# A change to a kernel

A Trainium2 kernel in raw Bass. Each change is traced through the code before it is run; then its result is given, and at the end why.

## The inputs

The reference program's inputs, by name, type and shape:

~~~text
x: float32 [16, 128, 256]
ctx_2048: float32 [16, 128, 256]
g_xattn: float32 [2]
g_ffn: float32 [2]
L0_xattn_time_decay: float32 [256]
L0_xattn_time_first: float32 [256]
L0_ffn_W_q: float32 [256, 128]
L0_ffn_keys: float32 [2, 64, 64]
L0_ffn_down_embed: float32 [512, 256]
L0_ffn_up_embed: float32 [512, 256]
L0_ffn_gate_w: float32 [256, 1024]
L0_ffn_up_w: float32 [256, 1024]
L0_ffn_down_w: float32 [1024, 256]
L1_xattn_Wq: float32 [256, 256]
L1_xattn_Wg: float32 [256, 256]
L1_xattn_bg: float32 [256]
L1_xattn_Wkv: float32 [512, 256]
L1_xattn_Wo: float32 [256, 256]
L1_ffn_expert_bias: float32 [8]
L1_ffn_gate_w: float32 [8, 256]
L1_ffn_w1: float32 [8, 128, 256]
L1_ffn_w2: float32 [8, 256, 128]
L1_ffn_w3: float32 [8, 128, 256]
L1_ffn_sw1: float32 [128, 256]
L1_ffn_sw2: float32 [256, 128]
L1_ffn_sw3: float32 [128, 256]
~~~

## The kernel

This version passes the check below. Parts that the changes do not touch are left out, as marked.

~~~python
from contextlib import ExitStack
import concourse.bass as bass
from concourse import mybir
ALU = mybir.AluOpType
ACT = mybir.ActivationFunctionType
F32 = mybir.dt.float32
F32R = mybir.dt.float32r
BF16 = mybir.dt.bfloat16
U32 = mybir.dt.uint32
AX_X = mybir.AxisListType.X
P = 128
NSEQ = 16
D = 256
C = D // P
GT = 4
GN = GT * P
NG = NSEQ // GT
NK = 64
TOPK = 8
NEXP = 512
EC = NEXP // P
HEADS = 16
HD = D // HEADS
HC = HEADS // C
KVW = P + HC
IC = 1024 // P
NE = 8
LN_EPS = 1e-5
Z_EPS = 1e-6
U_MOST = 60.0
LOWEST = -3.0e38
BANKS = 6
FIRST_MAINS = 3
GROUPS = [range(FIRST_MAINS), range(FIRST_MAINS, NG)]
TILES = NG * GT
def most_blocks(tiles):
    return (2 * P * tiles + NE * (P - 1)) // P
GROUP_BLOCKS = [most_blocks(len(mains) * GT) for mains in GROUPS]
GROUP_PAIRS = [(n + 1) // 2 for n in GROUP_BLOCKS]
PAIRS = sum(GROUP_PAIRS)
SENDS = 8
RESULTS = 6
ROW = D + 1
OUT_ROWS = 2 * P * TILES
LATER = KVW + TOPK * TOPK + C + (2 + C) * NE + TOPK + C * P + 4 * NK + NE * GT + GT + max(GROUP_BLOCKS) + P + 2 * TILES
PAD = P + 1
MAIN_FIRST = [0, 4, 8, 12]
WKV_FIRST = [0, 8, 4, 12]
MLP_UNITS = IC + EC
LAG = 3
RING = LAG + 1
UP = 2 * D
PEER_UP = D
UPS = IC * UP + EC * PEER_UP
def block_cols(w):
    return PEER_UP if w >= IC else UP
def block_at(w):
    return min(w, IC) * UP + max(w - IC, 0) * PEER_UP
def group_of(main):
    return 0 if main < FIRST_MAINS else 1
def pair_of(n):
    return (0, n) if n < GROUP_PAIRS[0] else (1, n - GROUP_PAIRS[0])
def pair_blocks(n):
    grp, i = pair_of(n)
    return min(2, GROUP_BLOCKS[grp] - 2 * i)
def steps(text):
    out = []
    for item in text.split(","):
        kind, g, *which = item.split()
        out += [(kind, int(g), int(part)) for part in which]
    return out
START = """wkv_in 0 0, setup 0 0, wkv_in 0 1, wkv_in 1 0, wkv_in 0 2, split 0 0, wkv_out 0 0, wkv_in 1 1, wkv_out 0 1, wkv_in 1 2,
    wkv_out 0 2 3, split 0 1, kv 0 0, wkv_out 0 4 5, kv 0 1, wkv_out 1 0, wkv_out 0 6 7, x_stats 0 0, wkv_out 1 1, mlp_in 0 0 1,
    wkv_out 1 2, mlp_in 0 2, wkv_out 1 3 4"""
PLAN = {
    ("mlp", 0): {
        1: "wkv_out 1 5, casts 0 0",
        2: "wkv_out 1 6 7, x_stats 1 0, kv 0 2",
        3: "route_in 0 1, kv 0 3, route_in 0 2, kv 0 4, route 0 0, wkv_in 2 0",
        4: "route 0 1, wkv_in 2 1, route 0 2 3, wkv_in 2 2",
        5: "route 0 4 5 6",
        6: "route 0 7 8, wkv_out 2 0",
        7: "wkv_out 2 1",
        8: "peer_in 0 0, wkv_out 2 2 3",
        9: "wkv_out 2 4 5, kv 1 0",
        10: "wkv_out 2 6 7, x_stats 2 0, kv 1 1",
        11: "mlp_in 1 0, kv 1 2",
        12: "mlp_in 1 1",
        13: "mlp 0 14 15, mlp_in 1 2, route_in 1 1 2",
    },
    ("mlp", 1): {
        1: "mlp_out 0 0, kv 1 3 4, route 1 0, kv 2 0",
        2: "route 1 1 2 3, kv 2 1",
        3: "route 1 4, wkv_in 3 0, kv 2 2",
        4: "route 1 5, wkv_in 3 1, kv 2 3",
        5: "wkv_in 3 2, route 1 6 7, kv 2 4",
        6: "route 1 8, wkv_out 3 0 1",
        7: "wkv_out 3 2 3",
        8: "peer_in 1 0, wkv_out 3 4 5",
        9: "kv 3 0",
        10: "wkv_out 3 6 7, x_stats 3 0, kv 3 1",
        11: "kv 3 2 3, mlp_in 2 0",
        12: "kv 3 4, clear 0 0, mlp_in 2 1",
        13: "mlp_in 2 2, route_in 2 1, mlp 1 14 15, route_in 2 2, route_in 3 1 2, qg 0 0 1",
    },
    ("mlp", 2): {
        1: "mlp_out 1 0, attn_in 0 0, route 2 0, route 3 0",
        2: "attn_in 0 1, route 2 1 2, route 3 1",
        3: "attn_in 0 2, route 2 3 4",
        4: "attn 0 0 1 2 3, route 2 5",
        5: "attn 0 4 5 6 7, route 2 6",
        6: "attn_in 1 0, attn 0 8, route 2 7 8",
        7: "attn 0 9 10, attn_in 1 1",
        8: "attn_in 1 2, peer_in 2 0, moe_in 0 0",
        9: "attn 1 0 1 2 3, moe_in 0 1, route 3 2",
        10: "attn 1 4 5 6 7, mlp_in 3 0",
        11: "moe_in 0 2, route 3 3",
        12: "moe 0 0 1, attn 1 8, mlp_in 3 1",
        13: "attn 1 9 10, mlp_in 3 2, moe_in 1 0, mlp 2 14 15, moe_in 1 1",
    },
    ("mlp", 3): {
        1: "mlp_out 2 0, attn_in 2 0, moe_in 1 2, route 3 4",
        2: "attn_in 2 1, moe 1 0 1, route 3 5",
        3: "attn_in 2 2, place 0 0 1 2",
# ... lines 125 to 127 left out
        7: "attn 2 9, place 1 0 1 2",
        8: "attn 2 10, peer_in 3 0, moe_in 2 0, rows 1 4 5, send 1 4 5",
        9: "moe_in 2 1, rows 1 6, send 1 6",
        10: "moe_in 2 2, rows 1 7, send 1 7",
        11: "moe 2 0 1, place 2 0 1 2",
        12: "rows 2 8 9 10, send 2 8 9 10",
        13: "mlp 3 14 15, rows 2 11, send 2 11, load 0 0 1 2",
    },
}
LAST = """mlp_out 3 0, attn_in 3 0, shared 0 0 1, shared 1 0, shared 2 0, attn_in 3 1, shared 1 1, shared 2 1,
# ... lines 138 to 142 left out
SCHED = steps(START)
for f in range(NG):
    for part in range(1, MLP_UNITS + 2):
        SCHED.append(("mlp", f, part))
        if f == 0 and 1 <= part <= MLP_UNITS - 2:
            SCHED.append(("split", 0, part + 1))
        if f == NG - 1 and LAG + 2 <= part < LAG + 2 + IC:
            SCHED.append(("expert", 0, part - LAG - 2))
        if part in PLAN[("mlp", f)]:
            SCHED += steps(PLAN[("mlp", f)][part])
SCHED += steps(LAST)
APPLY = {"wkv_in": 1, "route_in": 1, "attn_in": 1, "moe_in": 1, "mlp_in": 0}
TRANSPOSE = {kind: part + 1 for kind, part in APPLY.items()}
DEN_SCALE = {(0, 0): 0, (0, 1): 1, (1, 0): 0, (1, 1): 2}
NORM_ACT = {("wkv_in", 1), ("mlp_in", 0)}
XN_ORDER = {s[:2]: n for n, s in enumerate(s for s in SCHED if APPLY.get(s[0]) == s[2])}
SPLIT_ORDER = {s: n for n, s in enumerate(s for s in XN_ORDER if s[0] == "mlp_in")}
STATS = ("wkv_in", "x_stats", "attn_in", "moe_in")
STATS_ORDER = {s[:2]: n for n, s in enumerate(s for s in SCHED if s[0] in STATS and s[2] == 0)}
XN_COUNT = {s: sum(1 for r, m in XN_ORDER.items() if m <= n and (r in NORM_ACT) == (s in NORM_ACT))
            for s, n in XN_ORDER.items()}
ALL_UNITS = [("mlp", f, u) for f in range(NG) for u in range(MLP_UNITS)]
ROUTE_TURN = {s[1]: n for n, s in enumerate(s for s in SCHED if s[0] == "route" and s[2] == 2)}
HID_TURN = {s: n + 1 for n, s in enumerate(s for s in ALL_UNITS if s[2] >= IC)}
def wkv_seqs(g):
    return [WKV_FIRST[g] + t for t in range(GT)]
def route_seqs(g):
    return [2 * g, 2 * g + 1, 2 * g + 8, 2 * g + 9]
def main_seqs(f):
    return [MAIN_FIRST[f] + t for t in range(GT)]
def build(nc, io):
    with ExitStack() as ctx:
        def sb(name, shape, dt=F32):
            return ctx.enter_context(nc.sbuf_tensor(name, shape, dt))
        def sem(name):
            return ctx.enter_context(nc.semaphore(name))
        ring = [ctx.enter_context(nc.psum_tensor(f"ring{k}", [P, GN], F32)) for k in range(BANKS)]
        acc = [ctx.enter_context(nc.psum_tensor(f"acc{k}", [P, 2, D], F32)) for k in range(2)]
# ... lines 181 to 190 left out
        def const(width):
            at[0] += width
            return later[:, at[0] - width:at[0]]
# ... lines 194 to 209 left out
        with nc.sbuf_tensor("ax_l", [P, C, GN], F32R) as ax_l:
# ... lines 211 to 216 left out
        with nc.sbuf_tensor("qg_h", [P, C, UP], F32R) as qg_h:
# ... lines 218 to 222 left out
        with nc.sbuf_tensor("qg_l", [P, C, UP], F32R) as qg_l:
# ... lines 224 to 264 left out
        with nc.sbuf_tensor("ax_h", [P, C, GN], F32R) as ax_h:
# ... lines 266 to 268 left out
        act_s = [sb(f"act_s{k}", [P, GN]) for k in range(RING)]
        host_s = sb("host_s", [P, 2, GN])
# ... lines 271 to 307 left out
        with nc.sbuf_tensor("up_h", [P, UPS], F32R) as up_h:
            pass
        up_e = sb("up_e", [P, UPS])
        w_down = sb("w_down", [P, MLP_UNITS, D])
        x_rows = [nc.dram_tensor(f"x_rows{grp}", (n * P, ROW), F32, kind="Internal").ap()
                  for grp, n in enumerate(GROUP_BLOCKS)]
        y_rows = nc.dram_tensor("y_rows", (OUT_ROWS, D), F32, kind="Internal").ap()
# ... lines 315 to 322 left out
        x_blocks = [main_b_words[:, k * 2 * ROW:(k + 1) * 2 * ROW].rearrange("p (j d) -> p j d", j=2) for k in range(4)]
        x_block_t = [act_s[k][:, :].rearrange("p (c n) -> p c n", c=C) for k in range(2)]
        y_blocks = [act_s[2], act_s[3], v_t[0], v_t[1]] + [
            kv_sum[:, MAIN_FIRST[g] + 2:MAIN_FIRST[g] + GT, :].rearrange("p b m -> p (b m)")[:, 0:GN] for g in (1, 2)]
        hid_blocks = [rows[:, :, :].rearrange("p r n -> p (r n)") for rows in (pairs, pair_rep)]
# ... lines 328 to 351 left out
        xn_scaled = sem("xn_scaled")
        rstd_made = sem("rstd_made")
        high_ready = sem("high_ready")
        ev_ready = sem("ev_ready")
        first_values = sem("first_values")
        scanned = sem("scanned")
        own_scaled = sem("own_scaled")
        past_added = sem("past_added")
        recip_ready = sem("recip_ready")
        den_scaled = sem("den_scaled")
        den_ready = sem("den_ready")
        y_ready = sem("y_ready")
        k_ready = sem("k_ready")
        diff_ready = sem("diff_ready")
        exp_ready = sem("exp_ready")
        routes_ready = sem("routes_ready")
        exps_high = sem("exps_high")
        hid_ready = sem("hid_ready")
        down_done = sem("down_done")
        acc_free = sem("acc_free")
        gate_ready = sem("gate_ready")
        chosen_ready = sem("chosen_ready")
        shared_ready = sem("shared_ready")
        slots_ready = sem("slots_ready")
        owners_ready = sem("owners_ready")
        rows_scaled = sem("rows_scaled")
        rows_cleared = sem("rows_cleared")
        row_sent = [sem(f"row_sent{k}") for k in range(SENDS)]
        blocks_loaded = [sem(f"blocks_loaded{k}") for k in range(4)]
        home_ready = sem("home_ready")
        block_silu = sem("block_silu")
        y_sent = [sem(f"y_sent{k}") for k in range(RESULTS)]
        y_back = [sem(f"y_back{q}") for q in range(2 * FIRST_MAINS)]
        y_added = sem("y_added")
        tile_back = [sem(f"tile_back{t}") for t in range(GT)]
        zeros_ready = sem("zeros_ready")
        shared_loaded = sem("shared_loaded")
# ... lines 389 to 396 left out
        def block_source(w):
            return io["w_mlp"][w] if w < IC else io["w_peer"][w - IC]
        place = {}
        last_xt_read = {}
        def full(eng, key):
            k, n = place[key]
            eng.wait_ge(bank_full[k], n)
            return ring[k]
        def freed(eng, key):
            k, n = place[key]
            eng.wait_ge(bank_free[k], n)
        def weigh_values(eng, g, c):
            ee_a, v = ee_a_of[g], v_of[g]
            eng.wait_ge(ctx_loaded[g], 16 * C)
            freed(eng, (("wkv_in", g), "T", c))
            va = ee_a[c][:, :, :].rearrange("p s (t j) -> p s t j", t=GT)[:, :, :, 1:]
            return eng.tensor_tensor(va[:, 0], va[:, 1], v[c][:, :].rearrange("p (t j) -> p t j", t=GT), ALU.mult)
        def by_token(words):
            return words.rearrange("p (t j) -> p t j", t=GT)[:, :, 1:]
        def past_of(g, c, s):
            return ee_b_of[g][c][:, s, :].rearrange("p (t j) -> p t j", t=GT)[:, :, 0:P]
        def add_past(eng, g, c, s):
            own = by_token(ee_a_of[g][c][:, s, :])
            return eng.scalar_tensor_tensor(own, own, own_weight[:, c:c + 1], past_of(g, c, s), ALU.mult, ALU.add)
        def last_stats(step, seqs):
            if step in STATS_ORDER:
                return STATS_ORDER[step]
            return max(STATS_ORDER[("x_stats", g)] for g in range(NG) if set(seqs) & set(wkv_seqs(g)))
        def step_seqs(step):
            return (main_seqs(step[1]) if step[0] in ("mlp_in", "attn_in", "moe_in") else
                    route_seqs(step[1]) if step[0] == "route_in" else wkv_seqs(step[1]))
        def shifted(step):
            return any(last_stats(s, step_seqs(s)) == STATS_ORDER[step] or
                       s[0] != "wkv_in" and step[0] == "x_stats" and set(step_seqs(s)) & set(wkv_seqs(step[1]))
                       for s in NORM_ACT)
        def free_sem(key):
            return bank_free[place[key][0]]
        def unit_of(f, u):
            return f * MLP_UNITS + u
        def hidden_made(eng, n):
            kind, f, u = ALL_UNITS[n]
            if ALL_UNITS[n] in HID_TURN:
                eng.wait_ge(hid_ready, HID_TURN[ALL_UNITS[n]])
            else:
                freed(eng, ((kind, f), "B", u))
        def sent(eng, grp):
            for k in range(SENDS):
                done = sum(1 for g in range(GROUPS[grp][-1] + 1) for n in range(2 * GT) if (g * 2 * GT + n) % SENDS == k)
                eng.wait_ge(row_sent[k], 16 * done)
        def y_done(eng, n):
            for k in range(RESULTS):
                blocks = sum(pair_blocks(m) for m in range(k, n, RESULTS))
                if blocks:
                    eng.wait_ge(y_sent[k], 16 * blocks)
        def fetch_tile(eng, t):
            y_done(eng, PAIRS)
            if t >= 2:
                eng.wait_ge(y_added, 1)
            rows = slice(((NG - 1) * GT + t) * 2 * P, ((NG - 1) * GT + t + 1) * 2 * P)
            eng.dma_start(tile_homes[t // 2][:, t % 2, :, :],
                          y_rows[rows].rearrange("(a p) d -> p a d", p=P)).then_inc(tile_back[t], 16)
        def by_seq(words):
            return words.rearrange("p (a j h) -> p a h j", a=2, h=2)
        def halves(words):
            return words.rearrange("p (a h j) -> p a h j", a=2, h=2)
        def load_rows(eng, g, b):
            eng.dma_start(x_nat[:, b:b + 2, :], io["x"][b:b + 2].rearrange("b p d -> p b d")).then_inc(x_loaded[g], 16)
        def xt_wait(eng, n):
            if n > 0:
                k, turn = place[last_xt_read[n - 1]]
                eng.wait_ge(bank_full[k], turn)
# ... lines 468 to 472 left out
        def _(pe):
            uses = [0]
            def open_bank(key):
                k, n = uses[0] % BANKS, uses[0] // BANKS + 1
                uses[0] += 1
                place[key] = (k, n)
                if n > 1:
                    pe.wait_ge(bank_free[k], n - 1)
                return ring[k]
            def close_bank(key, last):
                last.then_inc(bank_full[place[key][0]], 1)
            def transpose_xn(step):
                n = XN_ORDER[step]
                pe.wait_ge(xn_scaled if step in NORM_ACT else xn_ready, XN_COUNT[step])
                for c in range(C):
                    key = (step, "T", c)
                    bank = open_bank(key)
                    for t in range(GT):
                        last = pe.transpose(bank[:, t * P:(t + 1) * P], xn[n % 2][:, t, c * P:(c + 1) * P], ident)
                    close_bank(key, last)
            def three_pass(out, wh, wl, xh, xl, first, final):
                pe.matmul(out, wl, xh, start=first, stop=False, skip_group_check=True)
                pe.matmul(out, wh, xl, start=False, stop=False, skip_group_check=True)
                return pe.matmul(out, wh, xh, start=False, stop=final, skip_group_check=True)
            def block_up(step, name, u, place_of):
                key = (step, name, u)
                bank = open_bank(key)
                first = block_at(u)
                for c in range(C):
                    cols = slice(first + place_of(c) * P, first + (place_of(c) + 1) * P)
                    last = three_pass(bank[:, :], up_h[:, cols], up_l[:, cols], xt_h[:, c, :], xt_l[:, c, :],
                                      c == 0, c == C - 1)
                close_bank(key, last)
                return key
            def down(f, u):
                n = unit_of(f, u)
                if u == 0 and f > 0:
                    pe.wait_ge(acc_free, 2 * f)
                hidden_made(pe, n)
                final = u == MLP_UNITS - 1
                for t in range(GT):
                    tok = slice(t * P, (t + 1) * P)
                    last = pe.matmul(acc[t // 2][:, t % 2, :], act_s[n % RING][:, tok], w_down[:, u, :],
                                     start=u == 0 and t % 2 == 0, stop=final, skip_group_check=True)
                last.then_inc(down_done, 1)
            def shared_down(step, g):
                pe.wait_ge(shared_ready, g + 1)
                for p in range(2):
                    key = (step, "S", p)
                    bank = open_bank(key)
                    for t in range(2):
                        tok = slice((2 * p + t) * P, (2 * p + t + 1) * P)
                        last = pe.matmul(bank[:, t * D:(t + 1) * D], hid_shared[g][:, tok], w_shared_down, start=t == 0,
                                         stop=True, skip_group_check=True)
                    close_bank(key, last)
            def transpose_blocks(n):
                pe.wait_ge(blocks_loaded[n % 4], 16 * (n // 4 + 1))
                key = (("blk", n), "T")
                bank = open_bank(key)
                for c in range(C):
                    for j in range(pair_blocks(n)):
                        last = pe.transpose(bank[:, (c * 2 + j) * P:(c * 2 + j + 1) * P],
                                            x_blocks[n % 4][:, j, c * P:(c + 1) * P], ident)
                close_bank(key, last)
            def block_expert(n, j):
                grp, i = pair_of(n)
                return pe.value_load(block_e[0:1, grp, 2 * i + j:2 * i + j + 1], min_val=0, max_val=NE - 1)
            def block_ups(n, experts):
                freed(pe, (("blk", n), "T"))
                key = (("blk", n), "U")
                bank = open_bank(key)
                for j, e in enumerate(experts):
                    for c in range(C):
                        last = pe.matmul(bank[:, j * 2 * P:(j + 1) * 2 * P], x_block_t[n % 2][:, c, j * P:(j + 1) * P],
                                         up_e[:, bass.ds(e * UP + c * 2 * P, 2 * P)], start=c == 0, stop=c == C - 1)
                close_bank(key, last)
            def transpose_hidden(n):
                freed(pe, (("blk", n), "U"))
                key = (("blk", n), "H")
                bank = open_bank(key)
                for j in range(pair_blocks(n)):
                    last = pe.transpose(bank[:, j * P:(j + 1) * P], hid_blocks[n % 2][:, j * P:(j + 1) * P], ident)
                close_bank(key, last)
            def block_downs(n, experts):
                freed(pe, (("blk", n), "H"))
                key = (("blk", n), "D")
                bank = open_bank(key)
                for j, e in enumerate(experts):
                    last = pe.matmul(bank[:, j * D:(j + 1) * D], hid_block_t[n % 2][:, j * P:(j + 1) * P],
                                     w_down[:, bass.ds(e, 1), :].rearrange("p u d -> p (u d)"), start=True, stop=True)
                close_bank(key, last)
            def spread(step, name, k):
                key = (step, name)
                bank = open_bank(key)
                pe.matmul(bank[:, :], sel_exps[:, k, :], exps_t_l[:, :], start=True, stop=False)
                last = pe.matmul(bank[:, :], sel_exps[:, k, :], exps_t_h[:, :], start=False, stop=True)
                close_bank(key, last)
# ... lines 570 to 572 left out
            def once(name, sem, n):
                if name not in first_use:
                    first_use.add(name)
                    pe.wait_ge(sem, n)
# ... lines 577 to 780 left out
        def _(act):
            def split_high(w):
                first, cols = block_at(w), block_cols(w)
                act.wait_ge(stage_loaded[w % 2], 32 * (w // 2 + 1))
                act.activation(up_h[:, first:first + cols], stage[w % 2][:, 0:cols], ACT.Copy).then_inc(wsplit_h, 1)
            def cast_consts():
                act.wait_ge(later_loaded, 16)
                act.wait_ge(sel_loaded, 48)
                act.activation(key_iota[:, :, :].rearrange("p a b -> p (a b)"), key_iota_f, ACT.Copy)
                act.activation(rank_w[:, :], rank_f, ACT.Copy)
                act.activation(bias_g[:, :], bg_cols, ACT.Copy, scale=0.5)
                act.wait_ge(pool_setup, 1)
                act.activation(identb[:, :], ident, ACT.Copy)
                act.activation(sel_picks[:, :, :].rearrange("k c p -> k (c p)"), sel_picks_f, ACT.Copy)
                act.activation(sel_exps[:, :, :].rearrange("k c p -> k (c p)"), sel_exps_f,
                               ACT.Copy).then_inc(casts_ready, 1)
# ... lines 797 to 805 left out
            for kind, g, part in SCHED:
# ... lines 807 to 872 left out
                elif kind == "route" and part == 4:
                    act.wait_ge(diff_ready, ROUTE_TURN[g] + 1)
                    act.activation(pair_d[:, :, :], pair_d[:, :, :], ACT.Exp)
                    act.activation(exps[:, g, :, 0:TOPK + NK], exps[:, g, :, 0:TOPK + NK], ACT.Exp).then_inc(exp_ready, 1)
                elif kind == "mlp_in" and part == 2:
                    xt_wait(act, SPLIT_ORDER[step])
                    for c in range(C):
                        bank = full(act, (step, "T", c))
                        act.activation(xt_h[:, c, :], bank[:, :], ACT.Copy).then_inc(high_ready, 1)
                elif kind == "qg":
                    act.wait_ge(attn_loaded, 32)
                    full(act, (("kv", NG - 1), "K", GT - 1))
                    act.activation(qg_h[:, part, :], wqg[:, part, :], ACT.Copy).then_inc(qg_high, 1)
                elif kind == "attn_in" and part == 2:
# ... lines 887 to 902 left out
                elif kind == "attn" and part < 4:
# ... lines 904 to 906 left out
                    if g > 0:
                        freed(act, (("attn", g - 1), "T", c))
                    act.activation(gate_t[:, c, :], bank[:, :], ACT.Tanh, bias=bias_g[:, c:c + 1],
                                   scale=0.5).then_inc(free_sem((step, "G", c)), 1)
                elif kind == "moe" and part == 0:
                    bank = full(act, (step, "S"))
                    act.activation(s_e[:, :, :], bank[:, 0:GT * NE].rearrange("p (t e) -> p t e", t=GT), ACT.Exp,
                                   scale=-1.0).then_inc(free_sem((step, "S")), 1)
                elif kind == "peer_in":
                    bank = full(act, (("peer_in", g), "PT"))
                    act.activation(by_seq(picks_t[0:TOPK + NK, :]), halves(bank[0:TOPK + NK, 0:GN // 2].bitcast(BF16)),
                                   ACT.Copy).then_inc(free_sem((("peer_in", g), "PT")), 1)
                    bank = full(act, (("peer_in", g), "ET"))
                    act.activation(by_seq(exps_t_h[0:TOPK + NK + 1, :]), halves(bank[0:TOPK + NK + 1, :]), ACT.Copy).then_inc(exps_high, 1)
                elif kind == "mlp":
                    u = part - 1
                    if u < MLP_UNITS:
                        n = unit_of(g, u)
                        bank = full(act, (step, "A", u))
                        if n >= RING:
                            act.wait_ge(down_done, n - RING + 1)
                        act.activation(act_s[n % RING][:, :], bank[:, :],
                                       ACT.Silu).then_inc(free_sem((step, "A", u)), 1)
                        if u == IC:
                            hidden_made(act, n - 1)
                            bank = full(act, (step, "EY"))
                            act.activation(host_s[:, 0, :], bank[:, :], ACT.Copy).then_inc(free_sem((step, "EY")), 1)
                elif kind == "moe":
                    bank = full(act, (step, "A"))
                    act.activation(hid_shared[g], bank[:, :], ACT.Silu).then_inc(free_sem((step, "A")), 1)
                elif kind == "fetch_tile" and part % 2:
                    fetch_tile(act, part)
                elif kind == "rows":
                    t = part
                    main = t // GT
                    b = main_seqs(main)[t % GT]
                    act.wait_ge(chosen_ready, main + 1)
                    for k in range(2):
                        n = 2 * t + k
                        if n >= SENDS:
                            act.wait_ge(row_sent[n % SENDS], 16 * (n // SENDS))
                        act.activation(to_send[n % SENDS][:, D:].bitcast(U32), home[:, t, k:k + 1], ACT.Copy)
                        act.activation(to_send[n % SENDS][:, 0:D], x_nat[:, b, :], ACT.Identity, bias=row_bias[:, t, k:k + 1],
                                       scale=row_scale[:, t, k:k + 1]).then_inc(rows_scaled, 1)
                elif kind == "blk":
                    n = part
                    if n == 0:
                        act.wait_ge(down_done, NG * MLP_UNITS)
                    if n < PAIRS:
                        key = (("blk", n), "T")
# ... lines 957 to 988 left out
        def _(dve):
            links = [0]
            def link(ins):
                links[0] += 1
                ins.then_inc(dve_link, 1)
                dve.wait_ge(dve_link, links[0])
            def free(key, ins):
                ins.then_inc(free_sem(key), 1)
                freed(dve, key)
            def moments(step, seqs):
                n = STATS_ORDER[step] % 2
                kept = mean_rstd[:, seqs[0]:seqs[0] + GT, :] if step[0] == "x_stats" else mv[:, n, :, :]
                for t, b in enumerate(seqs):
                    last = dve.bn_stats(stats[:, n, t, :], x_nat[:, b, :])
                link(last)
                for t in range(GT):
                    last = dve.bn_aggr(kept[:, t, :], stats[:, n, t, :])
                link(last)
                if shifted(step):
                    dve.tensor_scalar(minus_mean[:, n, :], kept[:, :, 0], -1.0, None, ALU.mult)
                dve.tensor_scalar(var_eps[:, n, :], kept[:, :, 1], LN_EPS, None, ALU.add).then_inc(var_ready, 1)
# ... lines 1010 to 1023 left out
            def residual(out, bank, gate):
                return dve.scalar_tensor_tensor(out, bank, gates[:, gate:gate + 1], out, ALU.mult, ALU.add)
            for kind, g, part in SCHED:
# ... lines 1027 to 1142 left out
                elif kind == "route" and part == 8:
# ... lines 1144 to 1151 left out
                    link(dve.tensor_tensor(r_sum[:, :, :], r_sum[:, :, :], zb, ALU.mult))
                    link(dve.scalar_tensor_tensor(r_sum[:, :, :], ix_f[:, :, :], float(NEXP // NK), r_sum[:, :, :],
                                                  ALU.is_ge, ALU.mult))
                    dve.tensor_reduce(exps[:, g, :, TOPK + NK], r_sum[:, :, :], AX_X, ALU.add).then_inc(routes_ready, 1)
                    dve.wait_ge(routes_ready, ROUTE_TURN[g] + 1)
                elif kind == "attn_in" and part == 2:
                    for c in range(C):
                        dve.wait_ge(attn_high, C * g + c + 1)
                        bank = full(dve, (step, "T", c))
                        dve.tensor_tensor(ax_l[:, c, :], bank[:, :], ax_h[:, c, :].bitcast(F32),
                                          ALU.subtract).then_inc(free_sem((step, "T", c)), 1)
                elif kind == "mlp_in" and part == 2:
                    n = SPLIT_ORDER[step]
                    for c in range(C):
                        dve.wait_ge(high_ready, C * n + c + 1)
                        bank = full(dve, (step, "T", c))
                        dve.tensor_tensor(xt_l[:, c, :], bank[:, :], xt_h[:, c, :].bitcast(F32),
                                          ALU.subtract).then_inc(free_sem((step, "T", c)), 1)
                elif kind == "peer_in":
                    dve.wait_ge(exps_high, g + 1)
                    bank = full(dve, (("peer_in", g), "ET"))
                    dve.tensor_tensor(by_seq(exps_t_l[0:TOPK + NK + 1, :]), halves(bank[0:TOPK + NK + 1, :]),
                                      by_seq(exps_t_h[0:TOPK + NK + 1, :].bitcast(F32)),
                                      ALU.subtract).then_inc(free_sem((("peer_in", g), "ET")), 1)
                elif kind == "mlp" and 1 <= part <= MLP_UNITS:
                    u = part - 1
                    n = unit_of(g, u)
                    s = act_s[n % RING]
                    if u >= IC:
                        if u == IC:
                            freed(dve, (step, "EY"))
                        w = host_s[:, 1, :]
                        if HID_TURN[("mlp", g, u)] > 1:
                            dve.wait_ge(hid_ready, HID_TURN[("mlp", g, u)] - 1)
                        bank = full(dve, (step, "RANK", u))
                        free((step, "RANK", u), dve.scalar_tensor_tensor(w, bank[:, :], float(TOPK), host_s[:, 0, :],
                                                                         ALU.is_gt, ALU.mult))
                        bank = full(dve, (step, ("EX", u)))
                        free((step, ("EX", u)), dve.tensor_tensor(w, w, bank[:, :], ALU.mult))
                        if u == MLP_UNITS - 1:
                            bank = full(dve, (step, "OVER"))
                            free((step, "OVER"), dve.tensor_tensor(w, w, bank[:, :], ALU.add))
                        freed(dve, (step, "A", u))
                        dve.tensor_tensor(s[:, :], s[:, :], w, ALU.mult).then_inc(hid_ready, 1)
                    else:
                        freed(dve, (step, "A", u))
                        bank = full(dve, (step, "B", u))
                        free((step, "B", u), dve.tensor_tensor(s[:, :], bank[:, :], s[:, :], ALU.mult))
                elif kind == "shared" and part == 1:
                    dve.wait_ge(rows_scaled, 2 * GT * (g + 1))
                    for p in range(2):
                        b = main_seqs(g)[2 * p]
                        bank = full(dve, (step, "S", p))
                        free((step, "S", p), residual(x_nat[:, b:b + 2, :].rearrange("p t d -> p (t d)"), bank[:, :], 3))
                elif kind == "mlp_out":
                    dve.wait_ge(down_done, (g + 1) * MLP_UNITS)
                    for p in range(2):
                        b = main_seqs(g)[2 * p]
                        residual(x_nat[:, b:b + 2, :], acc[p][:, :, :], 1).then_inc(acc_free, 1)
                    dve.wait_ge(acc_free, 2 * (g + 1))
                elif kind == "attn" and part < 2:
                    c = part
                    freed(dve, (step, "Q", c))
                    dve.scalar_tensor_tensor(q_f[:, c, :], er_s[:, 0, :], 1.0, er_s[:, 1, :], ALU.min,
                                             ALU.add).then_inc(qf_ready, 1)
                elif kind == "attn" and 4 <= part < 8:
# ... lines 1218 to 1223 left out
                    for c in range(C):
                        last = dve.tensor_tensor(
                            att[:, t, c * P:(c + 1) * P].rearrange("p (h d) -> p h d", h=HC),
                            bank[:, c * KVW:c * KVW + P].rearrange("p (h d) -> p h d", h=HC),
                            z_den[:, c * HC:(c + 1) * HC].unsqueeze(2).broadcast_to([P, HC, HD]), ALU.mult)
                    free((step, "AT", t), last)
                elif kind == "attn" and part == 8:
                    for c in range(C):
                        freed(dve, (step, "G", c))
                        bank = full(dve, (step, "T", c))
                        free((step, "T", c), dve.scalar_tensor_tensor(gated_t[:, c, :], gate_t[:, c, :], 1.0, bank[:, :],
                                                                      ALU.add, ALU.mult))
                elif kind == "attn" and part > 8:
                    p = part - 9
                    bank = full(dve, (step, "O", p))
                    b = main_seqs(g)[2 * p]
                    free((step, "O", p), residual(x_nat[:, b:b + 2, :].rearrange("p t d -> p (t d)"), bank[:, :], 2))
                elif kind == "moe" and part == 0:
                    freed(dve, (step, "S"))
                    link(dve.tensor_scalar(s_b[:, :, :], s_e[:, :, :], 1.0, None, ALU.add))
                    link(dve.reciprocal(s_b[:, :, :], s_b[:, :, :]))
# ... lines 1245 to 1364 left out
        def _(pool):
            def split_low(w):
                first, cols = block_at(w), block_cols(w)
                low = up_l[:, first:first + cols]
                pool.wait_ge(wsplit_h, w + 1)
                pool.tensor_tensor(low, stage[w % 2][:, 0:cols], up_h[:, first:first + cols].bitcast(F32),
                                   ALU.subtract).then_inc(wsplit_l, 1)
            pool.memset(minus_half[:, :], -0.5)
            pool.memset(ones[:, :], 1.0)
            for rows in (exps_t_h, exps_t_l, picks_t):
                pool.memset(rows[:, :] if rows is picks_t else rows[:, :].bitcast(F32), 0.0)
            for k in range(2):
                pool.memset(v_x[k][:, :, P:], 1.0)
# ... lines 1378 to 1384 left out
            for kind, g, part in SCHED:
                step = (kind, g)
                ee_a, ee_b, v = ee_a_of[g], ee_b_of[g], v_of[g]
                if step in STATS_ORDER and part == 0:
                    n = STATS_ORDER[step]
                    pool.wait_ge(var_ready, n + 1)
                    b = WKV_FIRST[g]
                    out = rstd2[:, b:b + GT] if kind == "x_stats" else rstd[:, n % 2, :]
                    for s in NORM_ACT:
                        if s[0] == "wkv_in" and STATS_ORDER[s] == n - 2:
                            pool.wait_ge(xn_scaled, XN_COUNT[s])
                    if shifted(step):
                        moved = shift2[:, b:b + GT] if kind == "x_stats" else shift[:, n % 2, :]
                        pool.tensor_tensor(out, var_eps[:, n % 2, :], minus_half[:, :], ALU.pow).then_inc(rstd_made, 1)
                        made += 1
                        pool.wait_ge(rstd_made, made)
                        pool.tensor_tensor(moved, minus_mean[:, n % 2, :], out, ALU.mult).then_inc(rstd_ready, 1)
                    else:
                        pool.tensor_tensor(out, var_eps[:, n % 2, :], minus_half[:, :], ALU.pow).then_inc(rstd_ready, 1)
                elif kind == "wkv_in" and part == 2:
                    for c in range(g == 0, C):
                        weigh_values(pool, g, c).then_inc(ev_ready, 1)
                elif kind == "wkv_out" and part < 3:
                    for c in range(C):
                        if DEN_SCALE.get((g, c)) == part:
                            den = by_token(ee_a[c][:, 1, :])
                            pool.wait_ge(den_scaled, C * g + c + 1)
                            pool.tensor_tensor(den, den, past_of(g, c, 1), ALU.add).then_inc(den_ready, 1)
                elif kind == "wkv_out" and part in (3, 5):
                    c = part // 2 - 1
                    y = by_token(ee_a[c][:, 0, :])
                    pool.wait_ge(own_scaled, C * g + c + 1)
                    pool.tensor_tensor(y, y, past_of(g, c, 0), ALU.add).then_inc(past_added, 1)
                    pool.wait_ge(past_added, C * g + c + 1)
                    pool.wait_ge(recip_ready, C * g + c + 1)
                    pool.tensor_tensor(y, y, by_token(ee_a[c][:, 1, :]), ALU.mult).then_inc(y_ready, 1)
                elif kind == "split":
                    split_low(part)
                elif kind == "qg":
                    pool.wait_ge(qg_high, part + 1)
                    pool.tensor_tensor(qg_l[:, part, :], wqg[:, part, :], qg_h[:, part, :].bitcast(F32),
                                       ALU.subtract).then_inc(qg_low, 1)
                elif kind == "clear":
                    pool.wait_ge(k_ready, NSEQ)
                    pool.memset(spare_row[:, 0:D], 0.0)
                    pool.iota(spare_row[:, D:].bitcast(U32), [[0, 1]], base=OUT_ROWS,
                              channel_multiplier=1).then_inc(zeros_ready, 1)
                elif kind == "send":
                    t = part
                    pool.wait_ge(slots_ready, g + 1)
                    pool.wait_ge(rows_cleared, 32)
                    for k in range(2):
                        n = 2 * t + k
                        pool.wait_ge(rows_scaled, n + 1)
                        pool.indirect_dma_start(x_rows[group_of(g)], bass.IndirectOffsetOnAxis(ap=slots[:, t, k:k + 1], axis=0),
                                                to_send[n % SENDS], None).then_inc(row_sent[n % SENDS], 16)
                elif kind == "blk" and part >= 3:
                    n = part - 3
                    grp, i = pair_of(n)
                    pool.wait_ge(home_ready, n + 1)
                    freed(pool, (("blk", n), "D"))
                    for j in range(pair_blocks(n)):
                        pool.indirect_dma_start(
# ... lines 1448 to 1451 left out
        def _(sp):
            def load_x(g):
                for p in range(2):
                    b = wkv_seqs(g)[2 * p]
                    load_rows(sp, g, b)
            def load_block(w):
                if w >= MLP_UNITS:
                    return
                if w >= 2:
                    sp.wait_ge(wsplit_l, w - 1)
                cols = block_cols(w)
                sp.dma_start(stage[w % 2][:, 0:cols], block_source(w)[:, 0:cols]).then_inc(stage_loaded[w % 2], 16)
                sp.dma_start(w_down[:, w, :], block_source(w)[:, cols:]).then_inc(stage_loaded[w % 2], 16)
            def load_ctx(g):
                for c in range(C):
                    sp.dma_start(v_of[g][c][:, :], io["ctx_t"][g, :, c, :]).then_inc(ctx_loaded[g], 16)
            def load_pair(n):
                if n >= PAIRS:
                    return
                grp, i = pair_of(n)
                sent(sp, grp)
                if n >= 4:
                    full(sp, (("blk", n - 4), "T"))
                    sp.wait_ge(home_ready, n - 3)
                wide = pair_blocks(n)
                sp.dma_start(x_blocks[n % 4][:, 0:wide, :],
                             x_rows[grp][i * 2 * P:(i * 2 + wide) * P].rearrange("(j p) d -> p j d", p=P)).then_inc(
                    blocks_loaded[n % 4], 16)
# ... lines 1480 to 1492 left out
            for kind, g, part in SCHED:
                step = (kind, g)
                if step == ("kv", 0) and part == GT:
                    sp.wait_ge(first_values, 1)
                    sp.wait_ge(ev_ready, C - 1)
                    full(sp, (step, "K", GT - 1))
                    load_ctx(2)
                elif step == ("kv", 1) and part == GT:
                    sp.wait_ge(ev_ready, C * 2 - 1)
                    full(sp, (step, "K", GT - 1))
# ... lines 1503 to 1507 left out
                elif kind == "clear":
                    sp.wait_ge(zeros_ready, 1)
                    for grp, n in enumerate(GROUP_BLOCKS):
                        sp.dma_start(x_rows[grp].rearrange("(n p) d -> p n d", p=P),
                                     spare_row.unsqueeze(1).broadcast_to([P, n, ROW])).then_inc(rows_cleared, 16)
                    sp.wait_ge(wsplit_l, MLP_UNITS)
                    sp.dma_start(stage[0][:, :], io["w_moe"][0][:, 0:UP]).then_inc(shared_loaded, 16)
                    sp.dma_start(w_shared_down, io["w_moe"][0][:, UP:]).then_inc(shared_loaded, 16)
                elif kind == "expert":
                    e = part
                    sp.wait_ge(down_done, unit_of(NG - 1, e) + 1)
                    sp.dma_start(up_e[:, e * UP:(e + 1) * UP], io["w_moe"][1 + e][:, 0:UP]).then_inc(experts_loaded, 16)
                    sp.dma_start(w_down[:, e, :], io["w_moe"][1 + e][:, UP:]).then_inc(experts_loaded, 16)
# ... lines 1521 to 1544 left out
def kernel(**inputs):
# ... lines 1546 to 1549 left out
    def chunked(w):
        return np.ascontiguousarray(w.reshape(-1, P, w.shape[-1]).transpose(1, 0, 2))
    def blocks(ups, down):
        up = np.stack(ups).reshape(len(ups), C, P, -1, P).transpose(3, 2, 1, 0, 4)
        return np.concatenate([up.reshape(-1, P, C * len(ups) * P), down.reshape(-1, P, D)], 2)
    def everywhere(v):
        return np.ascontiguousarray(np.broadcast_to(v, (P,) + v.shape))
# ... lines 1557 to 1576 left out
    arrays = {
# ... lines 1578 to 1582 left out
        "later": np.concatenate([
# ... lines 1584 to 1586 left out
            everywhere(np.tile(np.minimum(np.arange(GT, dtype=f32), 1), NE)),
# ... lines 1588 to 1603 left out
    for name, v in arrays.items():
        v = np.ascontiguousarray(v)
        feeds[f"in_{name}"] = v
        io[name] = nc.dram_tensor(f"in_{name}", v.shape, mybir.dt.from_np(v.dtype), kind="ExternalInput").ap()
    io["out"] = nc.dram_tensor("out_x", (NSEQ, P, D), F32, kind="ExternalOutput").ap()
# ... lines 1609 to 1612 left out
~~~

## The check

Each version is built for the chip and then run in the instruction-level simulator with its race detector on. The run must end, and the outputs must be finite and agree with the reference within bounds. A version can fail by a data race, a semaphore race, a deadlock, NaN or inf, wrong values, a read of memory that it has not written, or a refusal by the build. The simulator fills memory that was never written with NaN and refuses most reads of bytes that still belong to an earlier tile.

## Change 1, to the kernel above

~~~diff
--- before.py
+++ after.py
@@ -79,25 +79,23 @@
         3: "route_in 0 1, kv 0 3, route_in 0 2, kv 0 4, route 0 0, wkv_in 2 0",
         4: "route 0 1, wkv_in 2 1, route 0 2 3, wkv_in 2 2",
         5: "route 0 4 5 6",
-        6: "route 0 7 8, wkv_out 2 0",
-        7: "wkv_out 2 1",
-        8: "peer_in 0 0, wkv_out 2 2 3",
-        9: "wkv_out 2 4 5, kv 1 0",
-        10: "wkv_out 2 6 7, x_stats 2 0, kv 1 1",
-        11: "mlp_in 1 0, kv 1 2",
-        12: "mlp_in 1 1",
+        6: "route 0 7 8",
+        8: "peer_in 0 0, wkv_out 2 0 1",
+        9: "kv 1 0, wkv_out 2 2 3",
+        10: "kv 1 1, wkv_out 2 4 5",
+        11: "kv 1 2, wkv_out 2 6 7, x_stats 2 0, mlp_in 1 0",
+        12: "mlp_in 1 1, kv 1 3 4",
         13: "mlp 0 14 15, mlp_in 1 2, route_in 1 1 2",
     },
     ("mlp", 1): {
-        1: "mlp_out 0 0, kv 1 3 4, route 1 0, kv 2 0",
+        1: "mlp_out 0 0, route 1 0, kv 2 0",
         2: "route 1 1 2 3, kv 2 1",
         3: "route 1 4, wkv_in 3 0, kv 2 2",
         4: "route 1 5, wkv_in 3 1, kv 2 3",
         5: "wkv_in 3 2, route 1 6 7, kv 2 4",
         6: "route 1 8, wkv_out 3 0 1",
-        7: "wkv_out 3 2 3",
-        8: "peer_in 1 0, wkv_out 3 4 5",
-        9: "kv 3 0",
+        8: "peer_in 1 0, wkv_out 3 2 3",
+        9: "kv 3 0, wkv_out 3 4 5",
         10: "wkv_out 3 6 7, x_stats 3 0, kv 3 1",
         11: "kv 3 2 3, mlp_in 2 0",
         12: "kv 3 4, clear 0 0, mlp_in 2 1",
@@ -367,6 +365,8 @@
         routes_ready = sem("routes_ready")
         exps_high = sem("exps_high")
         hid_ready = sem("hid_ready")
+        y_picked = sem("y_picked")
+        values_scaled = sem("values_scaled")
         down_done = sem("down_done")
         acc_free = sem("acc_free")
         gate_ready = sem("gate_ready")
@@ -931,6 +931,7 @@
                             hidden_made(act, n - 1)
                             bank = full(act, (step, "EY"))
                             act.activation(host_s[:, 0, :], bank[:, :], ACT.Copy).then_inc(free_sem((step, "EY")), 1)
+                            act.sem_inc(y_picked, 1)
                 elif kind == "moe":
                     bank = full(act, (step, "A"))
                     act.activation(hid_shared[g], bank[:, :], ACT.Silu).then_inc(free_sem((step, "A")), 1)
@@ -1183,12 +1184,21 @@
                         w = host_s[:, 1, :]
                         if HID_TURN[("mlp", g, u)] > 1:
                             dve.wait_ge(hid_ready, HID_TURN[("mlp", g, u)] - 1)
-                        bank = full(dve, (step, "RANK", u))
-                        free((step, "RANK", u), dve.scalar_tensor_tensor(w, bank[:, :], float(TOPK), host_s[:, 0, :],
-                                                                         ALU.is_gt, ALU.mult))
-                        bank = full(dve, (step, ("EX", u)))
-                        free((step, ("EX", u)), dve.tensor_tensor(w, w, bank[:, :], ALU.mult))
-                        if u == MLP_UNITS - 1:
+                        if u < MLP_UNITS - 1:
+                            dve.wait_ge(values_scaled, (MLP_UNITS - 1 - IC) * g + u - IC + 1)
+                            bank = full(dve, (step, "RANK", u))
+                            free((step, "RANK", u), dve.scalar_tensor_tensor(s[:, :], bank[:, :], float(TOPK), s[:, :],
+                                                                             ALU.is_gt, ALU.mult))
+                            bank = full(dve, (step, ("EX", u)))
+                            free((step, ("EX", u)), dve.tensor_tensor(s[:, :], s[:, :], bank[:, :], ALU.mult))
+                            dve.sem_inc(hid_ready, 1)
+                            continue
+                        else:
+                            bank = full(dve, (step, "RANK", u))
+                            free((step, "RANK", u), dve.scalar_tensor_tensor(w, bank[:, :], float(TOPK), host_s[:, 0, :],
+                                                                             ALU.is_gt, ALU.mult))
+                            bank = full(dve, (step, ("EX", u)))
+                            free((step, ("EX", u)), dve.tensor_tensor(w, w, bank[:, :], ALU.mult))
                             bank = full(dve, (step, "OVER"))
                             free((step, "OVER"), dve.tensor_tensor(w, w, bank[:, :], ALU.add))
                         freed(dve, (step, "A", u))
@@ -1418,6 +1428,11 @@
                     pool.wait_ge(past_added, C * g + c + 1)
                     pool.wait_ge(recip_ready, C * g + c + 1)
                     pool.tensor_tensor(y, y, by_token(ee_a[c][:, 1, :]), ALU.mult).then_inc(y_ready, 1)
+                elif kind == "mlp" and IC <= part - 1 < MLP_UNITS - 1:
+                    s = act_s[unit_of(g, part - 1) % RING]
+                    pool.wait_ge(y_picked, g + 1)
+                    freed(pool, (step, "A", part - 1))
+                    pool.tensor_tensor(s[:, :], s[:, :], host_s[:, 0, :], ALU.mult).then_inc(values_scaled, 1)
                 elif kind == "split":
                     split_low(part)
                 elif kind == "qg":
~~~

### Trace

1. The diff, hunk by hunk.
   - PLAN mlp 0: `wkv_out 2` parts start at part 8 instead of 6, interleaved with `kv 1 0..2`; `x_stats 2 0` moves to part 11; `kv 1 3 4` moves from mlp 1 part 1 to mlp 0 part 12.
   - PLAN mlp 1: `wkv_out 3 2 3` moves from part 7 to 8, `wkv_out 3 4 5` from 8 to 9.
   - Two new semaphores, `y_picked` and `values_scaled`.
   - Scalar engine: `act.sem_inc(y_picked, 1)` after the EY copy into `host_s[:, 0, :]`.
   - Vector engine: units IC to MLP_UNITS-2 work in place on `s = act_s[n % RING]`, wait on `values_scaled`, and end with `dve.sem_inc(hid_ready, 1)` and `continue`.
   - GpSimd: a new branch multiplies `act_s` by `host_s[:, 0, :]` and increments `values_scaled`.

2. Constants. IC = 8, EC = 4, MLP_UNITS = 12, RING = 4, so the peer units are u = 8..11. The new Vector path and the GpSimd branch take u = 8, 9, 10; u = 11 stays on the old path. GpSimd's condition `IC <= part - 1 < MLP_UNITS - 1` gives parts 9, 10, 11, the same three units.

3. Schedule: does the moved work lose an order? `x_stats 2 0` still comes after `wkv_out 2 6 7` and before `mlp_in 1 0`, in one string: "kv 1 2, wkv_out 2 6 7, x_stats 2 0, mlp_in 1 0". `mlp_in 1` uses `main_seqs(1)` = 4..7, and `wkv_seqs(2)` = 4..7, so this order is needed and is kept. `kv 1` runs 0, 1, 2, 3, 4 in order and ends before `kv 2 0`. STATS_ORDER keeps the relative order of its statistics steps, since no other one stands between the old and new places of `x_stats 2`. The Tensor-side bodies of `kv` and `wkv_out` are left out, so their bank order cannot be followed further.

4. `values_scaled` counts. Vector waits for `(MLP_UNITS - 1 - IC) * g + u - IC + 1`: 3g + 1, 3g + 2, 3g + 3 for u = 8, 9, 10. With g = 0: 1, 2, 3; g = 1, u = 9: 5; g = 3, u = 10: 12. GpSimd increments three times per g in the same order, 12 in all. The counts agree.

5. `hid_ready` counts. HID_TURN gives 1..4 for g = 0. Vector adds one by `dve.sem_inc(hid_ready, 1)` for u = 8, 9, 10 and one by `.then_inc(hid_ready, 1)` at u = 11: four per g. Does the separate increment announce `s` before it is written? A separate semaphore instruction is no completion signal for an earlier engine instruction: the Trainium skill's PSUM page says that the sequencer waits only for dispatch. Here, though, the last write goes through `free((step, ("EX", u)), ...)`, whose body is `ins.then_inc(free_sem(key), 1)` and then `freed(dve, key)`. The Vector queue is held until that multiply has completed, and only then does `sem_inc` run. The wait in `free` covers this one.

6. The two writes to `s` on Vector: the RANK operation also passes through `free`, so the EX multiply sees it complete. In-place output equals its SBUF input exactly; the other input is PSUM, so at most one tensor input comes from PSUM. Legal.

7. Vector reads `s` after GpSimd: `dve.wait_ge(values_scaled, ...)` is met by an increment attached to the GpSimd multiply. GpSimd reads `s` after the Silu: `freed(pool, (step, "A", part - 1))` waits for the bank_free increment attached to that Silu. The dropped `freed(dve, (step, "A", u))` is therefore reached through GpSimd. GpSimd operands are both SBUF, F32, [P, GN]; no PSUM is touched.

8. GpSimd reads `host_s[:, 0, :]`. Who orders that read after its writer? The writer, at u == IC, is
   `act.activation(host_s[:, 0, :], bank[:, :], ACT.Copy).then_inc(free_sem((step, "EY")), 1)`,
   followed by `act.sem_inc(y_picked, 1)`. The completion increment goes to the EY bank's free semaphore. Between the copy and the `sem_inc` there is no wait, unlike in step 5.

   GpSimd waits only for `y_picked >= g + 1` and for the A bank of its own unit. For g = 0, u = 8: `y_picked >= 1` can be met once the Scalar sequencer has dispatched the copy, with the copy of 512 elements per partition still in flight. The A wait for u = 8 is met by the Silu, which precedes the copy on the same queue, so it says nothing of the copy.

9. Could another edge close it? The Silu's bank_free precedes the copy. The `hidden_made(act, n - 1)` wait also precedes the copy. Vector's `freed(dve, (step, "EY"))` holds Vector only; for u = 8 nothing passes from Vector to GpSimd between that wait and the multiply, since Vector then waits for `values_scaled`, which GpSimd itself produces. For u = 9, the A increment comes from a later Scalar instruction, the next Silu, and would give an order if Scalar completes in queue order; u = 8 has no such later instruction. The read for u = 8 stays unordered with the copy, in every g.

   What would it read on that race? At g > 0 the values of the previous g. The detector needs only the missing order.

10. Overwrite in the other direction: the copy of g + 1 over GpSimd's reads of g. Scalar waits for B of u = 7 in g + 1, freed by Vector, which by then has waited on `values_scaled` = 3g + 3. Those reads are ordered before the overwrite.

11. Deadlock through the new GpSimd waits at f = 0. After `mlp 0 9` GpSimd does split 10, and after `mlp 0 10` split 11. Its wait at part 9 needs up unit 8, whose split came after part 7. Part 10 needs unit 9, split after part 8. Part 11 needs unit 10, split after part 9. No unit needs a split that stands behind its own wait. The Tensor placement of EY and RANK is in left-out lines, so that part of the loop is not visible.

12. `continue` skips only the rest of the u-branch, and its `freed(dve, (step, "A", u))` is covered by step 7. PE's `down` waits on HID_TURN and then reads `act_s`; ordered by step 5.

13. Weighing. The counts, operand rules and in-place work hold. The one open edge is `host_s[:, 0, :]`: written by a Scalar copy whose completion goes to the EY semaphore, read by GpSimd on `y_picked`, which a detached increment raises. It is present in every group on u = 8 and is first met at f = 0. The forecast is a data race in SBUF. A remaining doubt is whether the simulator treats `sem_inc` as following the engine's completion, and the left-out Tensor lines for the moved steps.

Verdict before the run: it fails with a data race (chance of passing: 14 in 100).

### Result

The version failed with a data race.

~~~text
RaceCondition: Single-core race (core 0)
READ(host_s) without proper synchronization with prior op WRITE(host_s) which is Activation instruction #76, but this READ is only synchronized with Activation instructions through #75.
Prior Instruction I-3728 : ACT Activation wait:S[bank_full1]>=8 out=[dt.float32@host_s_set:[[1024, 128], [1, 512]]] in=[dt.float32@ring1_set:[[512, 128], [1, 512]], 0, 1, 0] func=ActivationFunctionType.Copy  update:S[bank_free1]++1
Current Instruction I-6482 :  PL TensorTensor wait:S[bank_free0]>=8 out=[dt.float32@act_s0_set:[[512, 128], [1, 512]]] in=[dt.float32@act_s0_set:[[512, 128], [1, 512]], dt.float32@host_s_set:[[1024, 128], [1, 512]]] op=AluOpType.mult  update:S[values_scaled]++1
~~~

## Trying a fix

Steps 8 and 9 found this. I-3728 is the Scalar copy into `host_s[:, 0, :]`, signalling only `bank_free1`; I-6482 is GpSimd's multiply on `act_s0`, unit 8. `y_picked` comes from the detached `act.sem_inc`. The repair waits on the EY bank's free semaphore, which the copy raises on completion.

~~~diff
--- before.py
+++ after.py
@@ -366,5 +366,4 @@
         exps_high = sem("exps_high")
         hid_ready = sem("hid_ready")
-        y_picked = sem("y_picked")
         values_scaled = sem("values_scaled")
         down_done = sem("down_done")
@@ -932,5 +931,4 @@
                             bank = full(act, (step, "EY"))
                             act.activation(host_s[:, 0, :], bank[:, :], ACT.Copy).then_inc(free_sem((step, "EY")), 1)
-                            act.sem_inc(y_picked, 1)
                 elif kind == "moe":
                     bank = full(act, (step, "A"))
@@ -1431,5 +1429,5 @@
                 elif kind == "mlp" and IC <= part - 1 < MLP_UNITS - 1:
                     s = act_s[unit_of(g, part - 1) % RING]
-                    pool.wait_ge(y_picked, g + 1)
+                    freed(pool, (step, "EY"))
                     freed(pool, (step, "A", part - 1))
                     pool.tensor_tensor(s[:, :], s[:, :], host_s[:, 0, :], ALU.mult).then_inc(values_scaled, 1)
~~~

The EY wait counts the copy's own completion increment, so all three GpSimd multiplies follow it. The next increment of that bank's semaphore comes after the Tensor engine has waited for this one, so no semaphore race should arise. Vector already waits on the same key, and the copy keeps its place, so no new deadlock is expected. The main risk is a second fault in the moved `kv` and `wkv_out` steps, whose bodies are partly left out. Chance of passing: 77 in 100.

The patched version passed the check.

The run confirms that waiting on the EY key orders the GpSimd reads after the Scalar copy, and that the moved `kv` and `wkv_out` steps pass beside it; the patched version was not run on a chip. The patch cures the fault and keeps the change's work on GpSimd. It gives up only the semaphore `y_picked`, which had no other use in the printed lines.

## Why change 1 failed

The deciding rule is in the Trainium skill's PSUM page: a semaphore increment of its own is a sequencer instruction, which waits only for the dispatch of earlier work, while an increment attached to an engine instruction fires on completion. Before the change Vector alone read the EY copy in `host_s[:, 0, :]`, behind `freed(dve, (step, "EY"))`. On a chip, GpSimd could multiply by stale `host_s` values.

The trace in hindsight. The forecast was right. Step 8 decided it, and step 9 looked for another edge and found none for u = 8, the unit of the reported read. The counts in steps 4 and 5 hold. Step 5 rightly separated the detached `hid_ready` increment, held behind `free`, from `y_picked`; the patched version keeps that increment and passes. The doubt in step 13 whether `sem_inc` follows completion is settled: the detector does not count it so. Steps 3 and 11 left the Tensor order open in left-out lines; the patched version shows that the moved steps neither deadlock nor race in the simulator.

To carry over. When a new consumer is signalled by a stand-alone semaphore increment after an engine instruction, check that the engine instruction is known to be complete before the increment is issued, or that another wait of the consumer covers it. Its own attached increment shows this, and so does one attached to a later instruction that completes after it, or to a drain. For each wait of the consumer, name the exact instruction that meets it and whether it precedes the write.
